# A change to a kernel

A Trainium2 kernel in raw Bass. Each change is traced through the code before it is run; then its result is given, and at the end why.

## The inputs

From the reference program:

~~~python
kernel_name = 'mk_gnn_resnorm_d2_gnn_r16_cf1a6d'
~~~

The reference program's inputs, by name, type and shape:

~~~text
x: float32 [6250, 128]
src: int32 [200000]
dst: int32 [200000]
edge_type_8: int32 [200000]
node_type_4: int32 [6250]
L0_gnn_W: float32 [128, 256]
L0_gnn_b: float32 [128]
L1_gnn_W_Q: float32 [4, 128, 128]
L1_gnn_W_K: float32 [4, 128, 128]
L1_gnn_W_V: float32 [4, 128, 128]
L1_gnn_W_edge: float32 [8, 128, 128]
L1_gnn_mu: float32 [8]
~~~

## The kernel

This version passes the check below. Parts that the changes do not touch are left out, as marked.

~~~python
from collections import namedtuple
from contextlib import ExitStack
import concourse.bass as bass
from concourse import mybir
ALU = mybir.AluOpType
ACT = mybir.ActivationFunctionType
AX = mybir.AxisListType.X
F32 = mybir.dt.float32
BF16 = mybir.dt.bfloat16
I32 = mybir.dt.int32
U32 = mybir.dt.uint32
P = 128
# ... lines 13 to 15 left out
WIN = 64
EDGE = WIN // 2
NW = 7
GCOLS = 18
HALF = 7
PERIOD = 2 * HALF + GCOLS
HOT_RING = 9
# ... lines 23 to 25 left out
FAR_PLACE = 2.0 ** 14
# ... lines 27 to 31 left out
def gnn_kernel(nc, x, src, dst, etype, ntype, w0, b0, wq, wk, wv, we, mu, out):
    N, D = x.shape
    E = src.shape[0]
    NT = wq.shape[0]
    ET = we.shape[0]
    assert D == P and NT * D == 512 and ET * D == 1024
    TILES = -(-N // P)
    LAST = N - (TILES - 1) * P
    NPAD = TILES * P
    NBLK = -(-E // BLOCK)
    EDGE_COLS = NBLK * COLS
    PAIRS1 = -(-(NPAD + EDGE) // P)
    ROWS1 = PAIRS1 * P
    assert NBLK == NPAD // WIN and NBLK % 2 == 0 and PAIRS1 == TILES + 1
    NCOLS = -(-E // P)
    CBLKS = -(-NCOLS // P)
    CFULL = E // P
    CTAIL = E - CFULL * P
    NAT = CBLKS * P
    NGR = NAT // PERIOD
    SLOTS = GCOLS * NW
    KEYS = TILES * NW
    KEY_W = KEYS + KEYS % 2
    BATCHES = GCOLS // BATCH
    MID = KEYS // 2
    TW = 3 * D + 2
    assert (NCOLS - 1) % PERIOD >= 2 * HALF
# ... lines 59 to 64 stand in the diff
    GEN_PAIRS = (TILES + 1) // 2
    FAR_RUNS = NAT
    LOOPS = (TILES - 3) // 2
    assert TILES * PERIOD >= NCOLS and NBLK == 2 * TILES and TILES % 2 == 1 and CFULL // P == CBLKS - 1 and CTAIL > 0
    assert FAR_TILES * FAR_TILE == N and N % COPY == 0 and NPAD + FAR_TILE <= ROWS1 and COPY <= P - EDGE
    SCALE = float(D) ** -0.5
    with ExitStack() as ctx:
        def sb(name, shape, dt=F32):
            return ctx.enter_context(nc.sbuf_tensor(name, shape, dt))
        def sem(name):
            return ctx.enter_context(nc.semaphore(name))
# ... lines 76 to 85 left out
        src_n = sb("src_n", [P, NAT], I32)
        et_n = sb("et_n", [P, NAT], I32)
        dst_n = sb("dst_n", [P, NAT], I32)
        gen_rows = sb("gen_rows", [P, D + 1])
        gen_hot = sb("gen_hot", [P, 2 * P])
        spare_n = sb("spare_n", [P, NAT], I32)
        digits = sb("digits", [P, 3, NAT], BF16)
        work = sb("work", [P, 2 * NAT + 2 * NT * D])
        ring = sb("ring", [P, 4 * COLS * 2 * D])
        stage = sb("stage", [P, 2], U32)
        identf = sb("identf", [P, P])
        onesf = sb("onesf", [P, P])
# ... lines 98 to 108 left out
        plan = sb("plan", [P, 4])
# ... lines 110 to 115 left out
        check_bias = sb("check_bias", [P, 2])
# ... lines 117 to 121 left out
        col_i = sb("col_i", [P, CBLKS], I32)
# ... lines 123 to 125 left out
        first_col = sb("first_col", [P, CBLKS])
        base_col = sb("base_col", [P, CBLKS])
        tile_low = sb("tile_low", [P, CBLKS])
        block_low = sb("block_low", [P, CBLKS])
        col_ok = sb("col_ok", [P, 3, CBLKS])
        of_slot = sb("of_slot", [P, SLOTS])
        of_group = sb("of_group", [P, P // PERIOD])
        int_t = sb("int_t", [P, 2, P], I32)
        spread_base = sb("spread_base", [P, CBLKS, P // PERIOD])
# ... lines 135 to 171 left out
        acc_flat = ring_part((TILES + 1) * (D + 1))
        acc = acc_flat.rearrange("p (t c) -> p t c", c=D + 1)
        x_nat = acc_flat[:, 0:TILES * D].rearrange("p (t d) -> p t d", d=D)
        kv_rows = ring_part(ET * 2 * D).rearrange("p (e c) -> p e c", c=2 * D)
# ... lines 176 to 179 left out
        near_flat = ring_high(2 * HALF * TW // 2)
        near_runs = [near_flat[:, 0:HALF * TW // 2], near_flat[:, HALF * TW // 2:], spare_n[:, 0:HALF * TW // 2].bitcast(F32)]
        near = [t.bitcast(BF16).rearrange("p (j c) -> p j c", c=TW) for t in near_runs]
        late_part = parts(picks, [TILES * P // 2], TILES * P)
        kv_before = late_part(ET * 2 * D).rearrange("p (e c) -> p e c", c=2 * D)
        typed_last = by_type(late_part(NT * D))
# ... lines 186 to 193 stand in the diff
        lo_i, key_i = lo_nat.bitcast(I32), key_nat.bitcast(I32)
        picked = picks[:, :].bitcast(BF16).rearrange("p (k h s) -> p k h s", h=TILES, s=P)
        sums_part = parts(sums, [0], SUMS)
# ... lines 197 to 201 left out
        col_keys = work[:, 0:2 * NAT].rearrange("p (a c) -> p a c", c=NAT)
        col_ids = col_keys[:, 0, :].bitcast(U32)
        ntype_rows = [work[:, 2 * NAT + k * P:2 * NAT + (k + 1) * P].bitcast(I32) for k in range(2)]
        x1_typedT = by_type(work[:, 2 * NAT + NT * D:2 * NAT + 2 * NT * D])
# ... lines 206 to 226 left out
        bank = [quads[i // 4][:, i % 4, :] for i in range(8)]
        far_scores = bank[5][:, 0:P]
        scores = quads[0][:, :, :].rearrange("p a b -> p (a b)")
        L = {n: sem("loaded_" + n) for n in ("src", "dst", "etype", "w0", "weights", "small")}
# ... lines 231 to 233 left out
        gates_passed = sem("gates_passed")
        consts_ready = sem("consts_ready")
        pool_step = sem("pool_step")
# ... lines 237 to 243 stand in the diff
        keys_ps = sem("keys_ps")
        places_ready = sem("places_ready")
        places_ps = sem("places_ps")
# ... lines 247 to 255 left out
        spans_ready = sem("spans_ready")
        x_low = sem("x_low")
        x_pads = sem("x_pads")
        acc_ready = sem("acc_ready")
        nat_ready = sem("nat_ready")
        lows_int = sem("lows_int")
        nat_cast = sem("nat_cast")
        tab_ps = sem("tab_ps")
        tab_copied = sem("tab_copied")
# ... lines 265 to 296 left out
        run_rows = [sem(f"run_rows{u}") for u in range(RUNS)]
# ... lines 298 to 361 left out
        def gate(e, s, value):
            e.wait_ge(s, value)
            e.sem_inc(gates_passed, 1)
        def general(e, i, high):
            return e.value_load(general_i[0:1, i:i + 1], min_val=0 if i in (3, 4) else 1, max_val=high)
        def general_start(e):
            e.wait_ge(general_ready, 1)
            return general(e, 0, NAT), general(e, 1, GEN_PAIRS)
# ... lines 370 to 378 left out
                end(i)
        CONSTS = 15
        STORED = 16 * (PAIRS1 // 2)
# ... lines 382 to 388 stand in the diff
        DIGIT_COLS = [k * CBLKS // 3 * P for k in range(4)]
        DIGIT_ALL = 3 * DIGIT_OPS
        DIGIT_STEP = 4
        KEY_OPS = 4
        KEY_COLS = [k * NAT // KEY_OPS for k in range(KEY_OPS + 1)]
        def tile(t):
            return Tile(t, t % 2, t // 2)
        def kv_of(tile):
            return {TILES - 1: kv_last, TILES - 2: kv_before}.get(tile.t, kv_rows)
# ... lines 398 to 402 left out
        def gathered_cols(i):
            return i * PERIOD
        def dense_cols(i):
            return i * PERIOD + 2 * HALF
        def by_period(t):
            return t.rearrange("p (k r) -> p k r", r=PERIOD)
# ... lines 409 to 423 left out
        CHUNKS = TILES // 7
# ... lines 425 to 431 left out
        def load_columns(e, tile, dram, s):
            blks = tile.rearrange("p (b e) -> p b e", e=P)
            full = CFULL // P
            e.dma_start(blks[:, 0:full, :], dram[0:full * P * P].rearrange("(b p e) -> p b e", p=P, e=P)).then_inc(s, 16)
            left = CFULL - full * P
            e.dma_start(blks[0:left, full, :], dram[full * P * P:CFULL * P].rearrange("(p e) -> p e", e=P)).then_inc(s, 16)
# ... lines 438 to 444 left out
        def _(sp):
# ... lines 446 to 453 left out
            sp.dma_start(w0_s, w0[:, :]).then_inc(L["w0"], 16)
            sp.dma_start(bias_b[:, :], b0.rearrange("(a d) -> a d", a=1).broadcast_to([P, D])).then_inc(L["weights"], 16)
            for c in range(TILES // 7):
                sp.wait_ge(x_low, c + 1)
                sp.dma_start(part_dram[7 * c * P:(7 * c + 7) * P, :].rearrange("(t p) c -> p t c", p=P),
                             x_parts[:, 7 * c:7 * c + 7, :]).then_inc(parts_stored, 16)
            for w_s, w in ((wq_s, wq), (wk_s, wk), (wv_s, wv), (we_s, we)):
                sp.dma_start(w_s, w.rearrange("t i o -> i t o")).then_inc(L["weights"], 16)
            sp.wait_ge(pads_ready, 3)
            load_columns(sp, et_n, etype, L["etype"])
            for k in range(2):
                sp.sem_inc(x1_stored[k], 16)
# ... lines 466 to 470 left out
            sp.dma_start(x1_dram[0:EDGE, :], zeros[0:EDGE, :]).then_inc(pads_stored, 16)
# ... lines 472 to 536 left out
            def begin(i):
                gate(sp, far_tiles_done, i + 1)
                at = i * FAR_TILE + EDGE
# ... lines 540 to 546 left out
            def load_typed(w):
                sp.dma_start(typed_rows[w % 2], typed_dram[:, :, w * WIN:(w + 1) * WIN]).then_inc(typed_loaded[w % 2], 16)
            def load_rows(i, k, s):
                sp.dma_start(x1_rows[k], x1_dram[bass.ds(i * P, P), :]).then_inc(s, 16)
            def store_y(i):
                low, high = max(0, EDGE - i * P), min(P, N + EDGE - i * P)
# ... lines 553 to 592 left out
        def _(pool):
            blk_ = slice((CBLKS - 1) * P, NAT)
            pool.memset(dst_n[:, blk_], -4096).then_inc(pads_ready, 1)
            pool.memset(src_n[:, blk_], 0).then_inc(pads_ready, 1)
            pool.memset(et_n[:, blk_], 0).then_inc(pads_ready, 1)
            pool.memset(x_nat[:, TILES - 1, :], 0.0).then_inc(x_pads, 1)
            pool.iota(col_i[:, :], pattern=[[P, CBLKS]], base=0, channel_multiplier=1).then_inc(consts_ready, 1)
            pool.iota(part_i[:, :], pattern=[[0, 1]], base=0, channel_multiplier=1).then_inc(consts_ready, 1)
            pool.iota(small_i[:, :], pattern=[[1, 2 * P]], base=0, channel_multiplier=0).then_inc(consts_ready, 1)
            pool.iota(tile_i[:, :], pattern=[[1, NGR]], base=0, channel_multiplier=0).then_inc(consts_ready, 1)
            pool.memset(identf[:, :], 0.0).then_inc(pool_step, 1)
# ... lines 604 to 606 left out
            pool.memset(onesf[:, :], 1.0).then_inc(consts_ready, 1)
            pool.memset(eps_col[:, :], LN_EPS).then_inc(consts_ready, 1)
            pool.memset(check_bias[:, 0:1], -0.5 * (NW - 1)).then_inc(consts_ready, 1)
            pool.memset(check_bias[:, 1:2], 0.25 * (NW - 1) ** 2 + 0.5).then_inc(consts_ready, 1)
# ... lines 611 to 615 left out
            pool.iota(int_t[:, 1, 0:SLOTS], pattern=[[1, GCOLS], [0, NW]], base=2 * HALF, channel_multiplier=0).then_inc(consts_ready, 1)
            pool.dma_start(mu_b[:, :], mu.rearrange("(a d) -> a d", a=1).broadcast_to([P, ET])).then_inc(L["small"], 16)
            def take_high(c):
                ts = slice(7 * c, 7 * c + 7)
                pool.wait_ge(x_high, c + 1)
                pool.tensor_tensor(x_nat[:, ts, :], x_nat[:, ts, :], x_parts[:, ts, 0:D], ALU.subtract).then_inc(x_rest, 1)
            def take_mid(c):
                ts = slice(7 * c, 7 * c + 7)
                pool.wait_ge(x_mid, c + 1)
                pool.tensor_tensor(x_parts[:, ts, 2 * D + 1:3 * D + 1], x_nat[:, ts, :], x_parts[:, ts, D + 1:2 * D + 1], ALU.subtract
                                   ).then_inc(x_low, 1)
            for c in range(CHUNKS):
                take_high(c)
                if c < 2:
                    take_mid(c)
# ... lines 631 to 636 stand in the diff
                gate(pool, gen_done, c + 1)
                pool.tensor_copy(stage[:, 0:1].bitcast(I32), src_n[:, bass.ds(c, 1)]).then_inc(gen_staged, 1)
                gate(pool, gen_staged, c + 1)
# ... lines 640 to 647 stand in the diff
                for j in range(HALF):
                    pool.indirect_dma_start(near[k % RUNS][:, j, :], None, part_dram,
                                            bass.IndirectOffsetOnAxis(ap=col_ids[:, first + j:first + j + 1], axis=0)
                                            ).then_inc(run_rows[k % RUNS], 16)
# ... lines 652 to 654 left out
            def far(it, c):
                gate(pool, far_done, it + 1)
                pool.tensor_copy(stage[:, 0:1].bitcast(I32), key_f[:, bass.ds(c, 1)]).then_inc(far_staged, 1)
# ... lines 658 to 663 left out
            for b in range(NBLK):
                if b >= SLOTS1:
                    pool.wait_ge(values_ps, b - SLOTS1 + 1)
                for j in range(min(COLS, NCOLS - b * COLS)):
                    gather(b % SLOTS1, j, key_idx[:, b * COLS + j:b * COLS + j + 1])
        @block.tensor
        def _(pe):
            pe.wait_ge(consts_ready, CONSTS)
            pe.wait_ge(places_ready, 1)
            pe.transpose(bank[3][0:4, 0:P], place_cols[:, :], identf[:, :]).then_inc(places_ps, 1)
            pe.sem_inc(pick_ps, HOT_RING)
            pe.sem_inc(slots_ps, 2)
            def tables():
                def turn(nat, first, blocks):
                    for b in blocks:
                        tr = pe.transpose(bank[first + b // 4][:, b % 4 * P:b % 4 * P + P], nat[:, b * P:(b + 1) * P], identf[:, :])
# ... lines 680 to 686 stand in the diff
                pe.wait_ge(nat_cast, 2)
# ... lines 688 to 701 stand in the diff
                if c % BATCH == 0 and (n == 0 or n == 1 and c == 0):
                    wait_hot(n, c // BATCH)
                pe.wait_ge(picked_ready, n * GCOLS + (c + 1))
                pe.matmul(bank[c % 2][:, 0:KEYS], hot_low[:, c % HOT_RING, :], hot_key[:, c % HOT_RING, 0:KEYS],
                          start=True, stop=True).then_inc(pick_ps, 1)
            def slot_sum(i, h):
                if h == 0:
                    pe.wait_ge(picked_ready, i * GCOLS + (GCOLS + 2))
                    if i == 0:
                        pe.wait_ge(slots_vec, 3)
                mm = pe.matmul(bank[2 + i % 2][0:SLOTS, 0:3 * D + 1], picked[:, i % 2, h, 0:SLOTS], x_parts[:, h, 0:3 * D + 1],
# ... lines 713 to 725 left out
            def run_sum(i, h):
                k = 2 * i + h
                pe.wait_ge(run_rows[k % RUNS], (k // RUNS + 1) * (16 * HALF))
# ... lines 729 to 735 left out
            def transpose_x(tile):
                pe.wait_ge(x_loaded[tile.k], (tile.turn + 1) * 16)
                pe.transpose(front(tile)[:, 0:P], x_tile[tile.k], identf[:, :]).then_inc(xT_ps, 1)
            def wait_mean(tile):
                pe.wait_ge(mean_ready, tile.t + 1)
            def transpose_mean(tile):
# ... lines 742 to 744 left out
                pe.transpose(front(tile)[:, P:2 * P], mean_s, identf[:, :]).then_inc(meanT_ps, 1)
            def first_product(tile):
# ... lines 747 to 749 left out
                at = front(tile)[:, 2 * P:3 * P]
                pe.matmul(at, xT, w0T[:, 0, :], start=True, stop=False)
                pe.matmul(at, meanT, w0T[:, 1, :], start=False, stop=True).then_inc(h_ps, 1)
# ... lines 753 to 756 left out
            def transpose_typed(tile):
                pe.wait_ge(x1_ready, tile.t + 1)
                pe.transpose(turned(tile), x1_tile[tile.k], identf[:, :]).then_inc(x1T_ps, 1)
# ... lines 760 to 786 left out
            def l0(i, late, early):
                for h in range(TILES):
# ... lines 789 to 850 left out
                        pe.wait_ge(belongs_ready, 2 * i + 3)
                    if 0 < i < ND - 1 and h == 2:
                        wait_hot(i + 1, 0)
# ... lines 854 to 866 stand in the diff
                    gate(pe, gen_hot_ready, c * GEN_PAIRS + t + 1)
                    for o in range(2):
                        mm = pe.matmul(bank[4][:, o * (D + 1):(o + 1) * (D + 1)], gen_hot[:, o * P:(o + 1) * P],
                                       gen_rows[:, :], start=True, stop=True)
                    mm.then_inc(gen_ps, 1)
            pe.wait_ge(x_low, CHUNKS)
            sweep(l0)
            third, before, last = tile(TILES - 3), tile(TILES - 2), tile(TILES - 1)
# ... lines 875 to 878 left out
            transpose_x(last)
            low_keys(third)
            transpose_typed(before)
            transpose_mean(last)
# ... lines 883 to 894 left out
            pe.wait_ge(picked_ready, ND * GCOLS + 2)
# ... lines 896 to 926 left out
            def transpose_prob(k, ahead):
                for g in range(groups(k)):
# ... lines 929 to 934 left out
                    for j in range(4):
                        at = (g * 4 + j) * P
# ... lines 937 to 950 left out
            def project_window(w):
                at = (2 + w % 2) * WIN
# ... lines 953 to 962 left out
            def far(it, c):
                gate(pe, far_gathered, it * 16 + 16)
                pe.transpose(bank[4][:, 0:P], far_rows[:, 0, 0:D], identf[:, :]).then_inc(far_keys_ps, 1)
# ... lines 966 to 971 left out
                pe.transpose(bank[4][:, 2 * P:3 * P], far_prob[:, 0:P], identf[:, :]).then_inc(far_probT_ps, 1)
# ... lines 973 to 1003 left out
        def _(act):
            for c in range(2):
                load_nat(act, c)
            def high(c):
                act.wait_ge(x_part_loaded[c], 16 if c < CHUNKS - 1 else 32)
                act.activation(x_parts[:, 7 * c:7 * c + 7, 0:D], x_nat[:, 7 * c:7 * c + 7, :], ACT.Copy).then_inc(x_high, 1)
            def mid(c):
                act.wait_ge(x_rest, c + 1)
                act.activation(x_parts[:, 7 * c:7 * c + 7, D + 1:2 * D + 1], x_nat[:, 7 * c:7 * c + 7, :], ACT.Copy).then_inc(x_mid, 1)
# ... lines 1013 to 1057 stand in the diff
                               bank[c % 2][:, 0:KEYS].rearrange("p (h w) -> p h w", w=NW), ACT.Copy).then_inc(picked_ready, 1)
            def copy_x(tile):
                act.wait_ge(xT_ps, tile.t + 1)
# ... lines 1061 to 1064 left out
            def deviation(tile):
                act.wait_ge(var_ready, tile.t + 1)
                act.activation(rstd[:, :], aggr[:, 1:2], ACT.Sqrt, bias=eps_col[:, 0:1]).then_inc(std_ready, 1)
# ... lines 1068 to 1070 left out
            def copy_projected(tile):
                act.wait_ge(v_ps, tile.t + 1)
                wait_row(act, tile)
                act.activation(kv_of(tile)[:, :, D:2 * D], value_product(tile).unsqueeze(1).broadcast_to([P, ET, D]), ACT.Copy
# ... lines 1075 to 1087 left out
            def l0(i, late, early):
                if i + 1 == ND:
                    return last_step(late, early)
                for c in range(GCOLS):
                    if c == 0:
                        act.wait_ge(slots_ps, i + 2)
                    take(i + 1, c, (i + 1) % 2)
# ... lines 1095 to 1102 left out
                    if early and c == 14:
                        copy_mean(early)
                    if early and c == GCOLS - 1:
# ... lines 1106 to 1115 stand in the diff
            deviation(before)
            copy_x(last)
            copy_projected(third)
            copy_mean(last)
            copy_high(third)
            copy_key(before)
            deviation(last)
            copy_projected(before)
            copy_high(before)
            copy_key(last)
            copy_projected(last)
            copy_high(last)
            for q in range(4):
                act.wait_ge(keys_ps, q + 1)
                at = slice(q * 512, min(NAT, (q + 1) * 512))
                act.activation(key_idx[:, at].bitcast(I32), bank[q][:, 0:at.stop - at.start], ACT.Copy).then_inc(keys_ready, 1)
            def exponent(k):
# ... lines 1133 to 1136 left out
                act.activation(corr[:, k.par:k.par + 1], floor2[:, k.par, 1:2], ACT.Exp, scale=-1.0,
                               bias=negmax[:, k.par:k.par + 1]).then_inc(corr_ready, 1)
# ... lines 1139 to 1142 left out
            def y_deviation(n):
                act.wait_ge(y_var, n + 1)
                root, moments = (end_rstd, end_aggr) if n == PAIRS1 - 1 else (rstd, aggr)
                act.activation(root[:, :], moments[:, 1:2], ACT.Sqrt, bias=eps_col[:, 0:1]).then_inc(y_std, 1)
            def far(it, c):
# ... lines 1148 to 1151 left out
                act.activation(far_corr, far_old, ACT.Exp, scale=-1.0, bias=far_new).then_inc(far_prob_ready, 1)
# ... lines 1153 to 1155 left out
            def far_end(i):
                gate(act, far_var, i + 1)
                act.activation(far_rstd, aggr[:, 1:2], ACT.Sqrt, bias=eps_col[:, 0:1]).then_inc(far_std, 1)
# ... lines 1159 to 1172 left out
        def _(dve):
            steps = [0]
            def setup(ins):
                steps[0] += 1
                ins.then_inc(setup_vec, 1)
                dve.wait_ge(setup_vec, steps[0])
            blks = lambda t: t.rearrange("p (b e) -> p b e", e=P)
            along = lambda t: t.unsqueeze(2).broadcast_to([P, CBLKS, P])
# ... lines 1181 to 1183 left out
            part_t, seven_t = int_t[:, 0, 0:4], int_t[:, 0, 10:12]
            dve.tensor_scalar(part_t[:, 0:1], part_i[:, :], PERIOD - 1, None, ALU.bitwise_and)
            dve.tensor_scalar(part_t[:, 1:2], part_i[:, :], 5, None, ALU.arith_shift_right)
# ... lines 1187 to 1204 stand in the diff
            setup(dve.tensor_tensor(place_cols[:, 0:1], place_cols[:, 1:2], place_cols[:, 1:2], ALU.mult))
            setup(dve.scalar_tensor_tensor(place_cols[:, 0:1], place_cols[:, 2:3], place_cols[:, 2:3], place_cols[:, 0:1],
# ... lines 1207 to 1262 stand in the diff
            dve.sem_inc(kw_low, 1)
            cols, pairs = general_start(dve)
# ... lines 1265 to 1276 stand in the diff
                dve.wait_ge(keys_vec, g + 1)
            def hot(n, par, q):
                dve.wait_ge(pick_ps, n * GCOLS + (q * BATCH + BATCH))
                for c in range(q * BATCH, (q + 1) * BATCH):
                    dve.tensor_scalar(hot_low[:, c % HOT_RING, :], iota_n[:, :], keys_g[:, par, 1, c:c + 1], None, ALU.is_equal)
                    ins = dve.tensor_scalar(hot_key[:, c % HOT_RING, :], iota_k[:, :], keys_g[:, par, 0, c:c + 1], None,
                                            ALU.is_equal)
                ins.then_inc(hot_ready, 1)
            def join_parts(n, par):
                y, rows = bank[2 + par], slot_rows[par]
                dve.wait_ge(slots_ps, n + 3)
                dve.tensor_copy(rows[0:SLOTS, :], y[0:SLOTS, 0:D + 1]).then_inc(slots_vec, 1)
                for p in range(1, 3):
                    dve.wait_ge(slots_vec, n * 3 + (p + 6))
                    dve.tensor_tensor(rows[0:SLOTS, 0:D], rows[0:SLOTS, 0:D], y[0:SLOTS, p * D + 1:(p + 1) * D + 1], ALU.add
# ... lines 1292 to 1300 left out
            def belong(i, h):
# ... lines 1302 to 1304 left out
                first = gathered_cols(i) + h * HALF
                for j in range(HALF):
                    ins = dve.tensor_scalar(belongs[h][:, j, :], iota_g[:, :], col_keys[:, 1, first + j:first + j + 1], None,
                                            ALU.is_equal)
                ins.then_inc(belongs_ready, 1)
# ... lines 1310 to 1322 left out
            def tile_link(tile, ins, k):
                ins.then_inc(tile_vec, 1)
                dve.wait_ge(tile_vec, tile.t * TV + k)
            def mean(tile, added):
# ... lines 1327 to 1332 left out
                dve.wait_ge(x_loaded[tile.k], (tile.turn + 1) * 16)
                dve.scalar_tensor_tensor(mean_s, x_tile[tile.k], deg[:, 1:2], mean_s, ALU.mult, ALU.add).then_inc(mean_ready, 1)
            def relu(tile):
                dve.wait_ge(h_ps, tile.t + 1)
                if tile.t == 0:
                    dve.wait_ge(L["weights"], 80)
# ... lines 1339 to 1343 left out
            def normalise_x1(tile):
                dve.wait_ge(std_ready, tile.t + 1)
                tile_link(tile, dve.reciprocal(rstd[:, :], rstd[:, :]), 7)
                dve.wait_ge(x1_stored[tile.k], (tile.turn + 1) * 16)
                dve.tensor_scalar(x1_tile[tile.k], rows_f, aggr[:, 0:1], rstd[:, 0:1], ALU.subtract, ALU.mult
                                  ).then_inc(x1_ready, 1)
            def by_types(tile):
                dve.wait_ge(x1T_ps, tile.t + 1)
                dve.wait_ge(types_loaded[tile.k], (tile.turn + 1) * 16)
# ... lines 1353 to 1355 left out
                for t in range(NT):
                    ins = dve.scalar_tensor_tensor(typed_of(tile)[:, t, :], ntype_rows[tile.k], float(t), turned(tile),
# ... lines 1358 to 1369 left out
            def edge_keys(k):
                at = slice(KEY_COLS[k], KEY_COLS[k + 1])
                if k == 0:
                    dve.wait_ge(L["etype"], 48)
                dve.scalar_tensor_tensor(key_f[:, at], src_n[:, at], float(ET), et_n[:, at], ALU.mult, ALU.add
                                         ).then_inc(keys_nat, 1)
            def digit_op(n):
                dve.wait_ge(*((digit_vec, n) if n else (keys_nat, KEY_OPS)))
                part, k = divmod(n, DIGIT_OPS)
                at = slice(DIGIT_COLS[part], DIGIT_COLS[part + 1])
                X, Y, Z = (digits[:, i, at] for i in range(3))
                near_dst, spare_d = dst_n[:, at], src_n[:, at]
                half = half_b[:, at]
                if k == 0:
                    ins = dve.tensor_scalar(spare_d, near_dst, 3, 15, ALU.arith_shift_right, ALU.bitwise_and)
                elif k == 1:
                    ins = dve.tensor_scalar(X, spare_d, -2.0, 16.0, ALU.mult, ALU.add)
                elif k == 2:
                    ins = dve.tensor_scalar(spare_d, near_dst, 7, None, ALU.bitwise_and)
                elif k == 3:
                    ins = dve.tensor_scalar(Y, spare_d, -2.0, 8.0, ALU.mult, ALU.add)
                elif k == 4:
                    ins = dve.scalar_tensor_tensor(Z, X, 0.25, X, ALU.mult, ALU.mult)
                elif k == 5:
                    ins = dve.scalar_tensor_tensor(half, Y, 0.25, Y, ALU.mult, ALU.mult)
                elif k == 7:
                    ins = dve.tensor_scalar(half, near_dst, 0.0, FAR_PLACE, ALU.is_lt, ALU.mult)
                else:
                    ins = dve.tensor_tensor(Z, Z, half, ALU.add)
                ins.then_inc(digit_vec, 1)
# ... lines 1400 to 1451 left out
                    relu(early)
                if i + 2 < ND:
                    hot(i + 2, i % 2, 1)
# ... lines 1455 to 1460 stand in the diff
                dve.tensor_scalar(gen_dst[:, :], dst_n[:, bass.ds(c, 1)], away[:, 1:2], None, ALU.add).then_inc(gen_vec, 1)
# ... lines 1462 to 1468 stand in the diff
                                      ).then_inc(gen_added, 1)
                    gate(dve, gen_added, c * GEN_PAIRS + t + 1)
                    dve.tensor_scalar(gen_dst[:, :], gen_dst[:, :], -2.0 * P, None, ALU.add).then_inc(gen_vec, 1)
                    gate(dve, gen_vec, c * (GEN_PAIRS + 1) + t + 2)
                dve.sem_inc(gen_done, 1)
# ... lines 1474 to 1478 left out
            third, before, last = tile(TILES - 3), tile(TILES - 2), tile(TILES - 1)
# ... lines 1480 to 1482 left out
            mean(last, added(ND))
# ... lines 1484 to 1501 left out
            dve.sem_inc(far_done, 1)
            dve.sem_inc(far_tiles_done, 1)
            dve.sem_inc(far_init, 1)
# ... lines 1505 to 1512 left out
            dve.sem_inc(state_ready, 1)
            dve.sem_inc(floor_ready, 1)
            dve.sem_inc(l1_init, 1)
            def maximum(k):
# ... lines 1517 to 1520 left out
                dve.scalar_tensor_tensor(negmax[:, k.par:k.par + 1], largest[:, :], -1.0, floor2[:, k.par, 0:1],
                                         ALU.mult, ALU.min).then_inc(max_ready, 1)
# ... lines 1523 to 1526 left out
            def update(k):
                at = slice(k.par, k.par + 1)
# ... lines 1529 to 1537 left out
            def copy_queries(w):
                dve.wait_ge(queries_ps, max(w + 1, 2))
                at = (2 + w % 2) * WIN
                dve.tensor_copy(queries[:, w % 2 * WIN:(w % 2 + 1) * WIN], bank[7][:, at:at + WIN]).then_inc(queries_ready, 1)
# ... lines 1542 to 1544 left out
            def y_link(n, ins, k):
                ins.then_inc(y_vec, 1)
# ... lines 1547 to 1674 left out
~~~

## The check

Each version is built for the chip and then run in the instruction-level simulator with its race detector on. The run must end, and the outputs must be finite and agree with the reference within bounds. A version can fail by a data race, a semaphore race, a deadlock, NaN or inf, wrong values, a read of memory that it has not written, or a refusal by the build. The simulator fills memory that was never written with NaN and refuses most reads of bytes that still belong to an earlier tile.

## Change 1, to the kernel above

~~~diff
--- before.py
+++ after.py
@@ -59,6 +59,7 @@
     ND = TILES
     RUNS = 3
     AWAY = 1.0e6
+    FINE = 16.0
     FAR_TILE = 125
     FAR_TILES = N // FAR_TILE
     COPY = 50
@@ -186,8 +187,7 @@
         kv_last = near_flat[:, 0:ET * 2 * D].rearrange("p (e c) -> p e c", c=2 * D)
         belongs = [t.bitcast(BF16).rearrange("p (j n) -> p j n", n=P) for t in (ring_part(HALF * P // 2), more_belongs[:, :])]
         check_a = near_flat[:, 0:NAT]
-        check_f = work[:, 0:NAT]
-        check_b = kv_rows.rearrange("p e c -> p (e c)")[:, 0:NAT]
+        check_b = kv_rows.rearrange("p e c -> p (e c)")[:, 0:NAT + CBLKS]
         nat_part = parts(picks, [0], TILES * P)
         lo_nat, key_nat, ids_nat = (nat_part(NAT) for _ in range(3))
         lo_dst = spare_n[:, :].bitcast(F32)
@@ -237,7 +237,7 @@
         pads_ready = sem("pads_ready")
         setup_vec = sem("setup_vec")
         inside_ready = sem("inside_ready")
-        inside_ps = sem("inside_ps")
+        key_copied = sem("key_copied")
         general_ready = sem("general_ready")
         keys_ready = sem("keys_ready")
         keys_nat = sem("keys_nat")
@@ -382,7 +382,10 @@
         key_j = check_a.bitcast(I32)[:, 0:KEY_W]
         PAIRS = [-(-(TILES - v) // 2) for v in range(2)]
         FILLS0 = -(-NBLK // SLOTS1)
-        TABLES = 17
+        TABLES = 12
+        KEY_TABLES = 5
+        CLEARED = 2
+        DVE_CHUNKS = 2
         KEY_BANK = (4, 5, 6, 4)
         PROB_BANK = (5, 6, 4, 5)
         DIGIT_OPS = 9
@@ -631,6 +634,10 @@
                 elif c > 2:
                     take_mid(c - 1)
             take_mid(CHUNKS - 1)
+            pool.wait_ge(x_low, CHUNKS)
+            for c in range(DVE_CHUNKS, CHUNKS):
+                ins = pool.memset(acc_flat[:, 7 * c * D:7 * (c + 1) * D if c < CHUNKS - 1 else (TILES + 1) * (D + 1)], 0.0)
+            ins.then_inc(acc_ready, 1)
             cols, pairs = general_start(pool)
             pool.wait_ge(L["src"], 48)
             with pool.Fori(0, cols) as c:
@@ -640,8 +647,10 @@
                 pool.indirect_dma_start(gen_rows[:, 0:D], None, x, bass.IndirectOffsetOnAxis(ap=stage[:, 0:1], axis=0)
                                         ).then_inc(gen_loaded, 16)
             pool.wait_ge(parts_stored, 16 * (TILES // 7))
-            pool.wait_ge(tab_copied, TABLES)
+            pool.wait_ge(tab_copied, 4)
             for k in range(2 * ND):
+                if k == RUNS - 1:
+                    pool.wait_ge(tab_copied, TABLES)
                 if k >= RUNS:
                     pool.wait_ge(runs_ps, k - RUNS + 1)
                 first = gathered_cols(k // 2) + k % 2 * HALF
@@ -680,7 +689,7 @@
                     return tr
                 last = CBLKS - 1
                 pe.wait_ge(inside_ready, 1)
-                pe.matmul(bank[7][:, 0:1], onesf[:, :], plan[:, 0:1], start=True, stop=True).then_inc(inside_ps, 1)
+                pe.matmul(bank[7][:, P:P + 1], onesf[:, :], plan[:, 0:1], start=True, stop=True).then_inc(tab_ps, 1)
                 pe.wait_ge(nat_cast, 1)
                 pe.wait_ge(places_ready, 2)
                 turn(ids_nat, 0, range(CBLKS)).then_inc(tab_ps, 1)
@@ -688,14 +697,15 @@
                 turn(lo_nat, 4, range(last))
                 pe.wait_ge(nat_ready, 1)
                 turn(lo_nat, 4, range(last, CBLKS)).then_inc(tab_ps, 1)
+                pe.wait_ge(nat_ready, 2)
+                pe.wait_ge(tab_copied, 4)
+                turn(key_nat, 0, range(CBLKS))
+                pe.wait_ge(nat_ready, 3)
+                pe.matmul(bank[3][0:SLOTS, 2 * P:2 * P + NGR], of_slot[:, :],
+                          spread_base[:, :, :].rearrange("p b c -> p (b c)"), start=True, stop=True).then_inc(tab_ps, 1)
                 pe.wait_ge(nat_cast, 3)
                 pe.wait_ge(tab_copied, 8)
-                pe.transpose(bank[3][:, P:2 * P], lo_dst[:, last * P:CBLKS * P], identf[:, :])
-                turn(lo_dst, 4, range(last)).then_inc(tab_ps, 1)
-                turn(key_nat, 0, range(CBLKS))
-                pe.wait_ge(nat_ready, 2)
-                pe.matmul(bank[3][0:SLOTS, 2 * P:2 * P + NGR], of_slot[:, :],
-                          spread_base[:, :, :].rearrange("p b c -> p (b c)"), start=True, stop=True).then_inc(tab_ps, 1)
+                turn(lo_dst, 4, range(CBLKS)).then_inc(tab_ps, 1)
             def wait_hot(n, q):
                 pe.wait_ge(hot_ready, n * BATCHES + (q + 2 * BATCHES + 1))
             def pick(n, c):
@@ -854,13 +864,14 @@
                     slot_sum(i, h)
             tables()
             cols, pairs = general_start(pe)
+            pe.wait_ge(key_copied, KEY_TABLES)
+            for c in range(GCOLS):
+                pick(0, c)
             pe.wait_ge(tab_copied, TABLES)
             pe.wait_ge(L["w0"], 16)
             for k in range(2):
                 tr = pe.transpose(bank[6][:, k * P:(k + 1) * P], w0_s[:, k * D:(k + 1) * D], identf[:, :])
             tr.then_inc(w0_ps, 1)
-            for c in range(GCOLS):
-                pick(0, c)
             with pe.Fori(0, cols) as c:
                 gate(pe, gen_loaded, c * 16 + 16)
                 with pe.Fori(0, pairs) as t:
@@ -1013,45 +1024,45 @@
             gathered, dense = slice(0, 2 * HALF), slice(2 * HALF, PERIOD)
             def cast(k, out, ints):
                 act.activation(out, ints, ACT.Copy).then_inc(nat_cast, 1)
-            def copy_table(k, first, out, which, blocks):
+            def copy_table(k, first, out, which, blocks, copied):
                 act.wait_ge(tab_ps, k)
                 for b in range(blocks):
                     at = slice(b * 512, min((b + 1) * 512, NAT))
                     act.activation(by_period(out[:, at])[:, :, which],
                                    by_period(bank[first + b][:, 0:at.stop - at.start])[:, :, which], ACT.Copy
-                                   ).then_inc(tab_copied, 1)
+                                   ).then_inc(copied, 1)
             for c in range(2):
                 high(c)
                 mid(c)
             high(2)
             high(3)
+            high(4)
             mid(2)
             act.wait_ge(consts_ready, CONSTS)
             act.wait_ge(spans_ready, 1)
-            act.activation(check_b, check_a, ACT.Square, bias=check_bias[:, 0:1]).then_inc(spans_ready, 1)
-            high(4)
+            act.activation(check_b[:, 0:NAT], check_a, ACT.Square, bias=check_bias[:, 0:1]).then_inc(spans_ready, 1)
+            high(5)
             mid(3)
-            act.wait_ge(spans_ready, 2)
+            act.wait_ge(spans_ready, 3)
             act.activation(check_b, check_b, ACT.Sign, scale=-1.0, bias=check_bias[:, 1:2], accum_out=plan[:, 0:1]
                            ).then_inc(inside_ready, 1)
-            high(5)
+            act.wait_ge(L["src"], 48)
+            cast(1, ids_nat, src_n[:, :])
             mid(4)
             high(6)
-            act.wait_ge(L["src"], 48)
-            cast(1, ids_nat, src_n[:, :])
             mid(5)
             act.wait_ge(lows_int, 1)
             cast(2, lo_nat, lo_i)
+            copy_table(2, 0, col_ids.bitcast(I32), gathered, 4, tab_copied)
             mid(6)
             act.wait_ge(lows_int, 2)
             cast(3, lo_dst, spare_n[:, :])
-            copy_table(1, 0, col_ids.bitcast(I32), gathered, 4)
-            copy_table(2, 4, col_keys[:, 1, :], dense, 4)
-            copy_table(3, 4, col_keys[:, 1, :], gathered, 3)
+            copy_table(3, 4, col_keys[:, 1, :], dense, 4, tab_copied)
             act.sem_inc(picked_ready, 2)
             act.sem_inc(kw_high, 1)
             def tables():
-                copy_table(4, 0, col_keys[:, 0, :], dense, 3)
+                copy_table(4, 0, col_keys[:, 0, :], dense, 3, key_copied)
+                copy_table(5, 4, col_keys[:, 1, :], gathered, 4, tab_copied)
             def take(n, c, par):
                 act.wait_ge(pick_ps, n * GCOLS + (HOT_RING + c + 1))
                 act.activation(picked[:, par, :, c * NW:(c + 1) * NW],
@@ -1106,10 +1117,10 @@
                         deviation(early)
             act.sem_inc(v_spread, 1)
             tables()
+            for c in range(GCOLS):
+                take(0, c, 0)
             act.wait_ge(w0_ps, 1)
             act.activation(w0T[:, :, :], by_type(bank[6][:, 0:2 * P]), ACT.Copy).then_inc(w0_ready, 1)
-            for c in range(GCOLS):
-                take(0, c, 0)
             sweep(l0)
             third, before, last = tile(TILES - 3), tile(TILES - 2), tile(TILES - 1)
             copy_key(third)
@@ -1187,18 +1198,27 @@
             dve.tensor_scalar(part_t[:, 2:3], part_i[:, :], 7, None, ALU.bitwise_and)
             dve.tensor_copy(part_t[:, 3:4], part_i[:, :])
             dve.tensor_scalar(int_t[:, 0, 8:9], part_i[:, :], 3, None, ALU.arith_shift_right)
+            tile_t = int_t[:, 0, 16:16 + CBLKS]
+            dve.tensor_scalar(tile_t, col_i[:, :], float(PERIOD - 2 * HALF), None, ALU.add)
             setup(dve.tensor_scalar(seven_t[:, 0:1], part_i[:, :], 147.0, None, ALU.mult))
             dve.tensor_copy(part_f[:, :], part_t)
             dve.tensor_scalar(tile_base[:, :], tile_i[:, :], float(P), None, ALU.mult)
             dve.tensor_copy(iota_s[:, :], small_i[:, :])
             dve.tensor_copy(of_slot[:, :], int_t[:, 1, 0:SLOTS])
+            dve.tensor_scalar(tile_t, tile_t, 5, None, ALU.arith_shift_right)
+            dve.tensor_scalar(col_i[:, :], col_i[:, :], 4, None, ALU.arith_shift_right)
             setup(dve.tensor_scalar(seven_t[:, 1:2], seven_t[:, 0:1], 10, None, ALU.arith_shift_right))
             dve.tensor_scalar(of_slot[:, :], of_slot[:, :], part_f[:, 0:1], None, ALU.is_equal)
             dve.tensor_scalar(of_group[:, :], iota_s[:, 0:P // PERIOD], part_f[:, 1:2], None, ALU.is_equal)
             dve.scalar_tensor_tensor(slot_part[:, :], seven_t[:, 1:2], -float(NW), part_f[:, 3:4], ALU.mult, ALU.add)
             place_t = int_t[:, 0, 8:9]
+            dve.tensor_scalar(block_low[:, :], col_i[:, :], FINE * WIN, -FINE * EDGE, ALU.mult, ALU.add)
+            dve.tensor_scalar(tile_low[:, :], tile_t, FINE * P, -FINE * P, ALU.mult, ALU.add)
             setup(dve.tensor_scalar(place_t, place_t, 12, None, ALU.add))
+            dve.scalar_tensor_tensor(col_ok[:, 0, :], tile_low[:, :], 0.0, block_low[:, :], ALU.add, ALU.max)
+            dve.scalar_tensor_tensor(col_ok[:, 1, :], tile_low[:, :], FINE * P, block_low[:, :], ALU.add, ALU.min)
             setup(dve.tensor_scalar(place_t, place_t, 15, None, ALU.bitwise_and))
+            dve.tensor_scalar(col_ok[:, 1, :], col_ok[:, 1, :], FINE * (P - NW), None, ALU.add)
             dve.tensor_scalar(place_cols[:, 1:2], place_t, -8.0, None, ALU.add)
             dve.tensor_scalar(place_cols[:, 2:3], part_f[:, 2:3], -4.0, None, ALU.add)
             setup(dve.memset(place_cols[:, 3:4], 1.0))
@@ -1207,56 +1227,46 @@
                                            ALU.mult, ALU.add))
             setup(dve.tensor_scalar(place_cols[:, :], place_cols[:, :], NEG, None, ALU.mult))
             dve.sem_inc(places_ready, 1)
-            setup(dve.tensor_scalar(int_t[:, 0, 0:CBLKS], col_i[:, :], float(PERIOD - 2 * HALF), None, ALU.add))
-            setup(dve.tensor_scalar(col_i[:, :], col_i[:, :], 4, None, ALU.arith_shift_right))
-            dve.tensor_scalar(block_low[:, :], col_i[:, :], float(WIN), -float(EDGE), ALU.mult, ALU.add)
             dve.wait_ge(places_ps, 1)
             dve.tensor_copy(places[:, :], bank[3][0:4, 0:P]).then_inc(places_ready, 1)
-            setup(dve.tensor_scalar(int_t[:, 0, 0:CBLKS], int_t[:, 0, 0:CBLKS], 5, None, ALU.arith_shift_right))
-            setup(dve.tensor_scalar(tile_low[:, :], int_t[:, 0, 0:CBLKS], float(P), -float(P), ALU.mult, ALU.add))
-            dve.scalar_tensor_tensor(col_ok[:, 0, :], tile_low[:, :], 0.0, block_low[:, :], ALU.add, ALU.max)
-            dve.scalar_tensor_tensor(col_ok[:, 1, :], tile_low[:, :], float(P), block_low[:, :], ALU.add, ALU.min)
             dve.wait_ge(L["dst"], 48)
-            setup(dve.tensor_copy(check_f, dst_n[:, :]))
-            setup(dve.tensor_copy(first_col[:, :], blks(check_f)[:, :, 0]))
-            dve.scalar_tensor_tensor(col_ok[:, 2, :], first_col[:, :], 0.0, col_ok[:, 0, :], ALU.add, ALU.is_lt)
-            setup(dve.scalar_tensor_tensor(col_ok[:, 1, :], first_col[:, :], float(NW - P), col_ok[:, 1, :], ALU.add, ALU.is_gt))
-            setup(dve.scalar_tensor_tensor(col_ok[:, 2, :], col_ok[:, 2, :], 0.0, col_ok[:, 1, :], ALU.add, ALU.add))
-            setup(dve.scalar_tensor_tensor(col_ok[:, 2, :], col_ok[:, 2, :], AWAY, first_col[:, :], ALU.mult, ALU.add))
-            dve.tensor_tensor(blks(check_a), blks(check_f), along(col_ok[:, 2, :]), ALU.subtract).then_inc(spans_ready, 1)
+            setup(dve.tensor_scalar(first_col[:, :], blks(dst_n[:, :])[:, :, 0], -float(P // 2), None, ALU.max))
+            dve.scalar_tensor_tensor(blks(check_a), blks(dst_n[:, :]), 1.0, along(first_col[:, :]), ALU.mult, ALU.subtract
+                                     ).then_inc(spans_ready, 1)
+            dve.scalar_tensor_tensor(col_ok[:, 0, :], first_col[:, :], -FINE, col_ok[:, 0, :], ALU.mult, ALU.add)
+            setup(dve.scalar_tensor_tensor(col_ok[:, 1, :], first_col[:, :], FINE, col_ok[:, 1, :], ALU.mult, ALU.subtract))
+            dve.scalar_tensor_tensor(check_b[:, NAT:NAT + CBLKS], col_ok[:, 0, :], 0.0, col_ok[:, 1, :], ALU.add, ALU.max
+                                     ).then_inc(spans_ready, 1)
             dve.wait_ge(L["src"], 48)
-            dve.tensor_scalar(lo_i, src_n[:, :], P - 1, None, ALU.bitwise_and).then_inc(lows_int, 1)
-            dve.tensor_scalar(spare_n[:, :], dst_n[:, :], P - 1, None, ALU.bitwise_and).then_inc(lows_int, 1)
             setup(dve.tensor_scalar(key_i, src_n[:, :], 7, None, ALU.arith_shift_right))
             dve.wait_ge(spans_ready, 1)
             setup(dve.scalar_tensor_tensor(key_nat, key_i, float(NW), check_a, ALU.mult, ALU.add))
-            dve.wait_ge(inside_ps, 1)
-            setup(dve.tensor_scalar(plan[:, 1:2], bank[7][:, 0:1], float(2 * E - P * NAT), None, ALU.is_equal))
+            dve.tensor_scalar(lo_i, src_n[:, :], P - 1, None, ALU.bitwise_and).then_inc(lows_int, 1)
+            dve.tensor_scalar(spare_n[:, :], dst_n[:, :], P - 1, None, ALU.bitwise_and).then_inc(lows_int, 1)
+            dve.wait_ge(tab_ps, 1)
+            setup(dve.tensor_scalar(plan[:, 1:2], bank[7][:, P:P + 1], float(2 * (E + NCOLS) - P * (NAT + CBLKS)), None, ALU.is_equal))
+            dve.sem_inc(nat_ready, 1)
             fast = plan[0:1, 1:2]
             setup(dve.tensor_scalar(away[:, 0:1], plan[:, 1:2], -AWAY, AWAY, ALU.mult, ALU.add))
             setup(dve.tensor_scalar(key_shift[:, :], away[:, 0:1], float(MID), None, ALU.add))
             dve.tensor_scalar(key_nat, key_nat, key_shift[:, 0:1], None, ALU.subtract).then_inc(nat_ready, 1)
             setup(dve.scalar_tensor_tensor(base_col[:, :], first_col[:, :], plan[:, 1:2], away[:, 0:1].broadcast_to([P, CBLKS]),
                                            ALU.mult, ALU.add))
+            groups_of = P // PERIOD
+            dve.scalar_tensor_tensor(spread_base[:, :, :], base_col[:, :].unsqueeze(2).broadcast_to([P, CBLKS, groups_of]), 1.0,
+                                     of_group[:, :].unsqueeze(1).broadcast_to([P, CBLKS, groups_of]), ALU.mult, ALU.mult
+                                     ).then_inc(nat_ready, 1)
             for i, (quick, full) in enumerate(((1, NAT), (1, GEN_PAIRS), (1, FAR_TILES), (NPAD, 0), (0, NPAD), (1, FAR_RUNS),
                                                (1, N // COPY), (STORED - 16, STORED))):
                 dve.tensor_scalar(general_i[0:1, i:i + 1], fast, float(quick - full), float(full), ALU.mult, ALU.add)
             setup(dve.tensor_scalar(away[:, 1:2], plan[:, 1:2], AWAY, None, ALU.mult))
             dve.sem_inc(general_ready, 1)
-            groups_of = P // PERIOD
-            dve.scalar_tensor_tensor(spread_base[:, :, :], base_col[:, :].unsqueeze(2).broadcast_to([P, CBLKS, groups_of]), 1.0,
-                                     of_group[:, :].unsqueeze(1).broadcast_to([P, CBLKS, groups_of]), ALU.mult, ALU.mult
-                                     ).then_inc(nat_ready, 1)
             setup(dve.tensor_scalar(iota_g[:, :], iota_s[:, 0:P], away[:, 0:1], None, ALU.add))
             dve.sem_inc(gen_done, 1)
-            def clear(c):
+            for c in range(DVE_CHUNKS):
                 dve.wait_ge(x_low, c + 1)
-                at = slice(7 * c * D, 7 * (c + 1) * D if c < CHUNKS - 1 else (TILES + 1) * (D + 1))
-                ins = dve.memset(acc_flat[:, at], 0.0)
-                if c == CHUNKS - 1:
-                    ins.then_inc(acc_ready, 1)
-            for c in range(CHUNKS):
-                clear(c)
+                ins = dve.memset(acc_flat[:, 7 * c * D:7 * (c + 1) * D], 0.0)
+            ins.then_inc(acc_ready, 1)
             dve.sem_inc(hot_ready, 2 * BATCHES)
             dve.sem_inc(slots_vec, 6)
             dve.sem_inc(acc_added, 1)
@@ -1265,12 +1275,11 @@
             dve.wait_ge(tab_ps, 4)
             at = (CBLKS - 1) * P
             dve.tensor_copy(by_period(col_keys[:, 0, at:at + P])[:, :, 2 * HALF:], by_period(bank[3][:, 0:P])[:, :, 2 * HALF:]
-                            ).then_inc(tab_copied, 1)
-            dve.tensor_copy(by_period(col_keys[:, 1, at:at + P])[:, :, 0:2 * HALF],
-                            by_period(bank[3][:, P:2 * P])[:, :, 0:2 * HALF]).then_inc(tab_copied, 1)
+                            ).then_inc(key_copied, 1)
             dve.scalar_tensor_tensor(slot_node[0:SLOTS, :], bank[3][0:SLOTS, 2 * P:2 * P + NGR], slot_part[0:SLOTS, :], tile_base[0:SLOTS, :],
-                                     ALU.add, ALU.subtract).then_inc(tab_copied, 1)
-            dve.wait_ge(tab_copied, TABLES)
+                                     ALU.add, ALU.subtract).then_inc(key_copied, 1)
+            dve.wait_ge(tab_copied, 8)
+            dve.wait_ge(key_copied, KEY_TABLES)
             def stage_keys(g, par):
                 dve.wait_ge(hot_ready, (g + 1) * BATCHES)
                 dve.tensor_copy(keys_g[:, par, :, :], col_keys[:, :, dense_cols(g):dense_cols(g) + GCOLS]).then_inc(keys_vec, 1)
@@ -1455,6 +1464,7 @@
             stage_keys(0, 0)
             for q in range(BATCHES):
                 hot(0, 0, q)
+            dve.wait_ge(tab_copied, TABLES)
             for h in range(2):
                 belong(0, h)
             with dve.Fori(0, cols) as c:
@@ -1462,7 +1472,7 @@
                 gate(dve, gen_vec, c * (GEN_PAIRS + 1) + 1)
                 with dve.Fori(0, pairs) as t:
                     dve.tensor_scalar(gen_hot[:, :], iota_s[:, :], gen_dst[:, 0:1], None, ALU.is_equal).then_inc(gen_hot_ready, 1)
-                    dve.wait_ge(acc_ready, 1)
+                    dve.wait_ge(acc_ready, CLEARED)
                     gate(dve, gen_ps, c * GEN_PAIRS + t + 1)
                     two = acc[:, bass.ds(t * 2, 2), :]
                     dve.tensor_tensor(two, two, bank[4][:, 0:2 * (D + 1)].rearrange("p (t c) -> p t c", c=D + 1), ALU.add
~~~

### Trace

1. Hunks in order.
 - `FINE` is added.
 - `check_f` goes, and `check_b` grows to NAT+CBLKS inside `kv_rows`.
 - `inside_ps` becomes `key_copied`.
 - `TABLES` is 12, `KEY_TABLES` 5, `CLEARED` 2, `DVE_CHUNKS` 2.
 - Pool clears acc chunks 2 and up, and starts gathers at `tab_copied` 4.
 - PE moves the plan sum to column P of bank 7 and reorders the table transposes; picks move ahead of w0.
 - ACT is reordered, and `copy_table` takes a semaphore.
 - DVE interleaves the column bounds, replaces the flags with a tail of `check_b`, moves `nat_ready`, and clears two chunks.

2. Sizes. `high(6)` is the last, so CHUNKS is 7. The asserts fit TILES 49, KEYS 343 and CBLKS 13, giving NAT 1664 and NGR 52. Block 12 sits alone at columns 0:128 of bank 3 or 7. The old `TABLES` was 4+4+3+3+3 = 17, which agrees. `check_b` needs 1677 of the 2048 words in `kv_rows`, so it fits.

3. `tab_copied` and `key_copied`. `copy_table` calls 2, 3 and 5 give 4+4+4 = 12. Call 4 gives 3 to `key_copied`, and DVE adds `bank[3][:, 0:P]` and `slot_node`, giving 5. ACT alone raises `tab_copied`, in the order 2, 3, 5, so 4 means ids and 8 means lo. Both totals are reachable.

4. `tab_ps`: plan sum 1, ids 2, lo_nat 3, `of_slot` matmul 4, lo_dst 5. All are PE in program order, and every waiter (DVE 1 and 4, ACT 2 to 5) names the matching number. The key transposes have no increment of their own, but the matmul behind them carries 4.

5. Does DVE read `bank[7][:, P:P + 1]` while PE writes bank 7? The lo_nat blocks 0 to 11 use banks 4 to 6. Block 12 waits `nat_ready` 1, whose `sem_inc` follows the `setup` that waits for that read. The Trainium skill forbids two engines in one bank and quadrant at once; this pair is ordered.

6. Other bank reuse. Key transposes enter banks 0 to 3 after `tab_copied` 4. The lo_dst blocks enter 4 to 7 after 8. DVE reads bank 3 after `tab_ps` 4 while ACT reads banks 0 to 2 and PE writes 4 to 7. Picks write banks 0 and 1, and later slots use 2 and 3, after `key_copied` 5. The w0 transposes take bank 6 after `tab_copied` 12, so copy 5 is done.

7. The w0T read of bank 6 on ACT now follows the takes. Could PE reuse bank 6 first? PE `l0(0)` goes on to picks of group 1, which need `picked_ready` increments from ACT takes behind w0T. The bank of `front(tile)` and the start of `sweep` are left out; the printed lines show no collision, and a small doubt remains.

8. Pool gathers at k=0 and 1 write `near_flat`, which holds `check_a`. Who still reads it? ACT Square is done before Sign via `spans_ready` 3, and copy 2 comes later on ACT. DVE's `key_nat` read sits in a `setup` ahead of `lows_int` 1, which ACT waits on before copy 2. So `tab_copied` 4 covers both readers. k=2 writes `spare_n`, and its reader lo_dst is finished at 12, where `if k == RUNS - 1` waits.

9. Shared `col_keys`. Pool reads gathered id columns while ACT and DVE write dense ones in row 0. DVE `stage_keys(0, 0)` reads columns 14 to 31 while copy 5 writes 0 to 13 of each period of row 1. The bytes are disjoint. `belong` reads gathered row 1 only after `tab_copied` 12.

10. `spans_ready`: the first increment is DVE's `check_a`. The second DVE one comes behind a `setup`, and ACT's Square only after its wait for 1. A wait at 1 can be met first only by `check_a`; 3 is the total. `acc_ready` has one increment each from Pool and DVE, and 2 is the total. `nat_ready` 1, 2, 3 are all from DVE in order.

11. Acc clears. Pool waits `x_low` 7 before memset of 1792:6450, and DVE waits 1 then 2 for 0:1792. `x_low` c+1 comes from `take_mid(c)`, after ACT `mid(c)` and Pool's own reads. Pool's last memset increments; each Q7 core works in order and completion needs all cores, so earlier memsets are covered. The add loop waits for 2 inside its body, and both loop bounds are at least 1.

12. Deadlock. ACT waits `tab_ps` 2 before `mid(6)`. PE needs `inside_ready`, `nat_cast` 1 and `places_ready` 2 for it, none from Pool's chunk 6. DVE's `x_low` 2 needs only early mids. Picks: `pick_ps` starts at 9, so `hot` q=0, 1 and 2 wait for no pick, and PE's first nine picks need only these and takes, which follow copy 5 on ACT. Copy 5 needs lo_dst, issued before picks. No cycle appears.

13. DVE chains without their own wait. `tile_t` is written, then the seven `setup` waits, then it is shifted; a further `setup` precedes `tile_low`, another precedes `col_ok`, another the in-place add. `int_t` 16:29 misses 0:4, 8 and 10:11. `col_i` is the first Pool iota, ahead of `part_i`, which DVE already uses.

14. Values. A real column with bounds met gives max ≤ 0, and 9.5−v > 0, so +1. One outside gives v ≥ 16, so −1. Deltas 0 to 6 give a square ≤ 9, so +1; 7 gives 16, so −1. Padding columns have first −64, so v is near 16·(6000+64) and counts −1, and their entries at −4032 also −1. The sum is 2(E+NCOLS) − P(NAT+CBLKS), as the test states.

15. Does first −64 in place of −4096 make a padding slot match? `slot_node` subtracts the tile base, 6144 or more there, so it is negative. Padding keys near −4032−171 lie outside the key range. No false match.

16. Operands are legal: SBUF fp32 and int32 on DVE and Pool, PSUM only on PE, DVE and ACT. No fault was found. The riskiest access is the early gather over `check_a`, closed by `key_nat` standing ahead of `lows_int`. The forecast is a pass, with doubt on the hidden bank 6 users.

Verdict before the run: it passes the check (chance of passing: 80 in 100).

### Result

The version passed the check. It also gave the right result on a Trainium2 chip.

## Why change 1 passed

A near version failed with a data race:

~~~text
PsumBankConflict: PSUM bank conflict (core 0): PE WRITE(banks1) and the earlier DVE READ(banks1) both use PSUM bank 7, partitions 0-31, and nothing orders them: the earlier instruction is DVE instruction #43 and engine PE is only synchronized with DVE instructions through #41.
Prior Instruction I-26248 : DVE TensorScalarPtr wait:S[tab_ps]>=1 out=[dt.float32@plan_set+1:[[4, 128], [1, 1]]] in=[dt.float32@banks1_set+1664:[[2048, 128], [1, 1]], 188470] op0=AluOpType.is_equal reverse0=False op1=AluOpType.bypass reverse1=False apply_transpose=False is_tensor_scalar_addr=False is_scalar_tensor_tensor=False is_tensor_tensor_scan=False negate_second_output=False  update:S[setup_vec]++1
[cut]
~~~

From that version to this one (the hunks that bear on the fault; 3 others are left out):

~~~diff
--- before.py
+++ after.py
@@ -695,15 +695,16 @@
                 turn(ids_nat, 0, range(CBLKS)).then_inc(tab_ps, 1)
                 pe.wait_ge(nat_cast, 2)
-                turn(lo_nat, 4, range(CBLKS)).then_inc(tab_ps, 1)
+                turn(lo_nat, 4, range(last))
                 pe.wait_ge(nat_ready, 1)
+                turn(lo_nat, 4, range(last, CBLKS)).then_inc(tab_ps, 1)
+                pe.wait_ge(nat_ready, 2)
                 pe.wait_ge(tab_copied, 4)
                 turn(key_nat, 0, range(CBLKS))
-                pe.wait_ge(nat_ready, 2)
+                pe.wait_ge(nat_ready, 3)
                 pe.matmul(bank[3][0:SLOTS, 2 * P:2 * P + NGR], of_slot[:, :],
                           spread_base[:, :, :].rearrange("p b c -> p (b c)"), start=True, stop=True).then_inc(tab_ps, 1)
                 pe.wait_ge(nat_cast, 3)
                 pe.wait_ge(tab_copied, 8)
-                pe.transpose(bank[3][:, P:2 * P], lo_dst[:, last * P:CBLKS * P], identf[:, :])
-                turn(lo_dst, 4, range(last)).then_inc(tab_ps, 1)
+                turn(lo_dst, 4, range(CBLKS)).then_inc(tab_ps, 1)
             def wait_hot(n, q):
                 pe.wait_ge(hot_ready, n * BATCHES + (q + 2 * BATCHES + 1))
@@ -1245,4 +1246,5 @@
             dve.wait_ge(tab_ps, 1)
             setup(dve.tensor_scalar(plan[:, 1:2], bank[7][:, P:P + 1], float(2 * (E + NCOLS) - P * (NAT + CBLKS)), None, ALU.is_equal))
+            dve.sem_inc(nat_ready, 1)
             fast = plan[0:1, 1:2]
             setup(dve.tensor_scalar(away[:, 0:1], plan[:, 1:2], -AWAY, AWAY, ALU.mult, ALU.add))
~~~

The tightest place is PSUM bank 7. PE puts the plan sum in `bank[7][:, P:P + 1]`, DVE reads it into `plan[:, 1:2]`, and `lo_nat` block 12 also lands in bank 7, at columns 0 to 127. The columns differ, but the Trainium skill's PSUM page makes a bank and quadrant shared by two engines a collision whatever the address, so an order is needed.

Here `turn(lo_nat, 4, range(last))` fills only banks 4 to 6. PE then stops at `pe.wait_ge(nat_ready, 1)` before block 12. That count comes from `dve.sem_inc(nat_ready, 1)`, which follows a `setup` that waits for the read's own `setup_vec` increment. So the read has completed before bank 7 is written.

The near version issued `turn(lo_nat, 4, range(CBLKS))` with no such wait. Its message names bank 7, the DVE read that waits `tab_ps` 1 and writes `plan_set`, and a PE write to `banks1`; the PE instruction is not printed, but is likely the block 12 transpose. "Only synchronized with DVE instructions through #41" against read #43 matches the missing wait.

With the extra count, the shifted key and `spread_base` moved to `nat_ready` 2 and 3, and PE's waits moved with them.

The trace in hindsight. Step 5 decided it: it names the bank, both engines and the `sem_inc` behind the `setup`. Step 12 holds: PE calls `tables()` ahead of `pe.wait_ge(x_low, CHUNKS)` and `sweep(l0)`, and `inside_ready`, `nat_cast` 1 and `places_ready` 2 need nothing from Pool's chunk 6. Step 7 is too broad on the picks: `picked_ready` reaches 2 + 18 = 20 ahead of the w0T read, so the first two picks of group 1, which need 19 and 20, wait for no take behind it; only the third and later do. Step 7 also rested on left-out lines for bank 6; the simulator pass settles that no checked conflict arose there, and the chip run gave the right result. Recounted and agreeing: 12 and 5 increments, 1677 of 2048 words, acc range 1792:6450, the five `tab_ps` counts.

To carry over. When a PSUM value is moved into a bank that a later transpose also fills, check that the other engine's read has completed before that write, by bank and quadrant rather than by column.
